# A change to a kernel

A Trainium2 kernel in raw Bass for eight cores. Each change is traced through the code before it is run; then its result is given, and at the end why.

## The inputs

From the reference program:

~~~python
kernel_name = 'mk_recurrent_d1_jaxref_r8_241f96'
_drawn_inputs = setup_inputs
def setup_inputs(seed: int=0):
    np.random.seed(seed)
    _w = jnp.asarray
    def _L0_attn_setup():
        import jax, jax.numpy as jnp
        import numpy as np
        H = 512
        D = H // 4
        key = jax.random.key(seed)
        k1, k2, k3, k4, k5 = jax.random.split(key, 5)
        x = jax.random.normal(k1, (4, 512, H), dtype=jnp.float32)
        s_in = 1.0 / np.sqrt(H)
        Wqkv = jax.random.normal(k2, (H, 3 * D), dtype=jnp.float32) * s_in
        bqkv = jax.random.normal(k3, (3 * D,), dtype=jnp.float32) * 0.01
        Wo = jax.random.normal(k4, (D, H), dtype=jnp.float32) * (1.0 / np.sqrt(D))
        bo = jax.random.normal(k5, (H,), dtype=jnp.float32) * 0.01
        return {'x': x, 'Wqkv': Wqkv, 'bqkv': bqkv, 'Wo': Wo, 'bo': bo}
    _L0_attn_in = _L0_attn_setup()
    def _L0_ffn_setup():
        import jax, jax.numpy as jnp
        import numpy as np
        H = 512
        I = 1792
        G = 128
        def dequant(q, s, g=G):
            O, In = q.shape
            return (q.reshape(O, In // g, g).astype(s.dtype) * s[:, :, None]).reshape(O, In)
        key = jax.random.key(seed)
        ks = jax.random.split(key, 7)
        x = jax.random.normal(ks[0], (2, 256, H), dtype=jnp.float32)
        def mk_qlinear(kq, ksc, out_d, in_d):
            q = jax.random.randint(kq, (out_d, in_d), -8, 8, dtype=jnp.int32)
            s = jax.random.uniform(ksc, (out_d, in_d // G), dtype=jnp.float32, minval=0.005, maxval=0.02)
            return (q, s)
        gate_q, gate_s = mk_qlinear(ks[1], ks[2], I, H)
        up_q, up_s = mk_qlinear(ks[3], ks[4], I, H)
        down_q, down_s = mk_qlinear(ks[5], ks[6], H, I)
        return {'x': x, 'gate_q': gate_q, 'gate_s': gate_s, 'up_q': up_q, 'up_s': up_s, 'down_q': down_q, 'down_s': down_s}
    _L0_ffn_in = _L0_ffn_setup()
    _d = {'L0_attn_x': _L0_attn_in['x'], 'L0_attn_Wqkv': _L0_attn_in['Wqkv'], 'L0_attn_bqkv': _L0_attn_in['bqkv'], 'L0_attn_Wo': _L0_attn_in['Wo'], 'L0_attn_bo': _L0_attn_in['bo'], 'L0_ffn_gate_q': _L0_ffn_in['gate_q'], 'L0_ffn_gate_s': _L0_ffn_in['gate_s'], 'L0_ffn_up_q': _L0_ffn_in['up_q'], 'L0_ffn_up_s': _L0_ffn_in['up_s'], 'L0_ffn_down_q': _L0_ffn_in['down_q'], 'L0_ffn_down_s': _L0_ffn_in['down_s']}
    _x0 = _d['L0_attn_x']
    _d['L0_attn_x'] = jax.random.normal(jax.random.fold_in(jax.random.key(seed), 1), (1, 2048, 512), dtype=_x0.dtype)
    del _x0
    return _d
def setup_inputs(seed=0):
    import zlib
    import numpy as np
    out = dict(_drawn_inputs(seed))
    spreads = {}
    factors = {'L0_attn_bo': 2.688}
    for name, (base, spread) in spreads.items():
        noise = np.random.default_rng([zlib.crc32(name.encode()), seed]).standard_normal(out[name].shape)
        drawn = base * np.exp(spread * noise) if base else spread * noise
        out[name] = jnp.asarray(drawn.astype(out[name].dtype))
    for name, factor in factors.items():
        out[name] = (out[name] * factor).astype(out[name].dtype)
    return out
~~~

## The kernel

This version passes the check below. Parts that the changes do not touch are left out, as marked.

~~~python
from contextlib import ExitStack
import concourse.bass as bass
from concourse import mybir
F32 = mybir.dt.float32
F16 = mybir.dt.float16
BF16 = mybir.dt.bfloat16
I32 = mybir.dt.int32
ALU = mybir.AluOpType
ACT = mybir.ActivationFunctionType
AX_X = mybir.AxisListType.X
AX_XY = mybir.AxisListType.XY
CORES = 8
P = 128
ROWS = 2048
OWN = ROWS // CORES
HID = 512
D = HID // 4
INNER = 1792
LN_EPS = 1e-5
HT = HID // P
OT = INNER // P
RT = ROWS // P
QT = OWN // P
BANK = 512
GROUPS = ((0, 2), (2, 4), (4, 8), (8, 12), (12, 16))
NG = len(GROUPS)
# ... lines 27 to 29 left out
PAIRS = OT // 2
GATE_AT = 0
UP_AT = GATE_AT + OT * HT
DOWN_AT = UP_AT + OT * HT
BO_AT = DOWN_AT + HT * OT
# ... lines 35 to 44 left out
INVERSE_BITS = float((127 + 127) << 23)
SPLITS = ((0, 0), (0, 1), (1, 0))
POOL_LAST, DVE_LAST = (0, 1), (2, 3)
P_RING = 4
S_RING = 5
PV_LAG = 4
H_RING = 3
Y_RING = 4
# ... lines 53 to 58 stand in the diff
    def down(tile):
        return [("y", tile, j) for j in range(HT)]
    steps = []
    for u in range(PAIRS):
        gu = gate_up(u)
        if u == 0:
            steps.append(gu)
        elif u == 1:
            steps.append(gu + down(0) + down(1))
# ... lines 68 to 95 stand in the diff
    return kind != "y" and tile in POOL_ADDS and at == HT - 1
def both_added(tile):
# ... lines 98 to 104 stand in the diff
        gate16 = sb("gate16", [P, HT, INNER], F16)
        up16 = sb("up16", [P, HT, INNER], F16)
        down16 = sb("down16", [P, OT, HID], F16)
        cols = sb("cols", [P, COLUMNS], F32)
        gate_col = cols[:, GATE_AT:UP_AT].rearrange("p (o g) -> p o g", g=HT)
        up_col = cols[:, UP_AT:DOWN_AT].rearrange("p (o g) -> p o g", g=HT)
        down_col = cols[:, DOWN_AT:BO_AT].rearrange("p (j t) -> p j t", t=OT)
        bo_col = cols[:, BO_AT:BQKV_AT]
        bqkv_col = cols[:, BQKV_AT:COLUMNS]
        gate_dq = sb("gate_dq", [P, OT, HT], F32)
        up_dq = sb("up_dq", [P, OT, HT], F32)
        down_dq = sb("down_dq", [P, HT, OT], F32)
# ... lines 117 to 121 left out
        ident = sb("ident", [P, P], F32)
# ... lines 123 to 132 left out
        unfit = sb("unfit", [P, 4], F32)
# ... lines 134 to 138 left out
        xnT = sb("xnT", [P, 2, HT, ROWS], F16)
        bn6 = sb("bn6", [P, RT, 6], F32)
        mean_var = sb("mean_var", [P, RT, 2], F32)
        var_eps = sb("var_eps", [P, RT], F32)
        minus_mean = sb("minus_mean", [P, RT], F32)
        minus_half = sb("minus_half", [P, RT], F32)
        x_add = sb("x_add", [P, RT], F32)
# ... lines 146 to 152 stand in the diff
        q16 = sb("q16", [P, 2, OWN], F16)
        k16 = sb("k16", [P, 2, ROWS], F16)
        v16 = sb("v16", [P, 2, RT, D + 1], F16)
        max_parts = sb("max_parts", [P, QT, NG], F32)
        max_col = sb("max_col", [P, QT], F32)
        max_less = sb("max_less", [P, QT], F32)
        neg_max = sb("neg_max", [P, OWN], F16)
        p16 = sb("p16", [P, P_RING, 2, 2, OWN], F16)
# ... lines 161 to 165 left out
        g32 = sb("g32", [P, G_RING, 2, OWN], F32)
        u32 = sb("u32", [P, G_RING, 2, OWN], F32)
        silu32 = sb("silu32", [P, 2, OWN], F32)
        h32 = sb("h32", [P, 2, 2, OWN], F32)
        h16 = sb("h16", [P, H_RING, 2, 2, OWN], F16)
        y_part = sb("y_part", [P, Y_RING, HT, OWN], F32)
        bank = [ctx.enter_context(nc.psum_tensor(f"bank{b}", [P, BANK], F32)) for b in range(8)]
        k_ps, v_ps, max_ps, q_ps = bank[2], bank[3], bank[4:6], bank[6]
# ... lines 174 to 179 stand in the diff
            rstd_ready xn_ready xn_act_ready xn_transposed xn_hi_ready xn_lo_ready q_product
            k_product v_product q32_ready k32_ready q_hi_ready q_lo_ready
# ... lines 182 to 189 stand in the diff
        def drained(item):
            if drained_by_vector(item):
                return s["dve_drained"], DVE_ITEMS.index(item) + 1
            return s["act_drained"], ACT_ITEMS.index(item) + 1
        def produced(item):
            return s["ffn_product"], FFN_ITEMS.index(item) // 2 + 1
        def ffn_out(item):
            pair, half = divmod(FFN_ITEMS.index(item), 2)
            held = ffn_ps[(pair - AHEAD) % F_RING]
            if pair < AHEAD:
                held = bank[7] if pair % 2 == 0 else bank[6] if pair < EARLY else bank[5]
            return held[:, half * OWN:(half + 1) * OWN]
        def silu_of(u):
# ... lines 203 to 208 stand in the diff
            return bank[xT_at(t)].rearrange("p (i r) -> p i r", r=P)
        def early(pair):
            return FFN_ITEMS[2 * pair:2 * pair + 2]
        def tiles_of(c):
            return range(*GROUPS[c])
        def rows_of(c):
            return slice(GROUPS[c][0] * P, GROUPS[c][1] * P)
# ... lines 216 to 219 left out
        outv = outT.rearrange("(j p) r -> p j r", p=P)
        block = ctx.enter_context(nc.Block())
        @block.sync
        def _(sp):
            xv = x.rearrange("(t p) h -> p t h", p=P)
            for c in range(NG):
                t0, t1 = GROUPS[c]
# ... lines 227 to 232 stand in the diff
            sp.wait_ge(s["out_stored"], 16 * (1 + len(DVE_LAST)))
        @block.gpsimd
        def _(pool):
            nc.gpsimd.memset(ones16[:], 1.0).then_inc(s["ones_ready"], 1)
            nc.gpsimd.memset(ones_rows[:], 1.0).then_inc(s["ones_ready"], 1)
            nc.gpsimd.memset(ident[:], 0.0).then_inc(s["ident_zeroed"], 1)
            nc.gpsimd.memset(shift_up[:], float(2 ** SHIFT_EXP)).then_inc(s["consts_ready"], 1)
# ... lines 240 to 246 left out
            nc.gpsimd.memset(ysum[:], 0.0).then_inc(s["ysum_zeroed"], 1)
# ... lines 248 to 252 left out
            def scale_w(m):
                part = slice(m * D, (m + 1) * D)
                pool.wait_ge(s["fit_ready"], 1)
                nc.gpsimd.tensor_scalar(wqkv32[:, :, part], wqkv32[:, :, part], fit[:, 0:1], 0.0,
                                        ALU.mult, ALU.add).then_inc(s["w_scaled"], 1)
            def w_lo(m, n):
# ... lines 259 to 261 left out
                nc.gpsimd.tensor_tensor(wqkv16[:, 1, :, part], wqkv32[:, :, part],
                                        wqkv16[:, 0, :, part], ALU.subtract).then_inc(s["wqv_ready"], 1)
# ... lines 264 to 290 left out
            def add_y(tile):
                js = [j for j in range(HT) if not drained_by_vector(("y", tile, j))]
                pool.wait_ge(*drained(("y", tile, js[-1])))
                if tile == 0:
                    pool.wait_ge(s["ysum_zeroed"], 1)
                else:
                    pool.wait_ge(s["y_added"], tile)
                nc.gpsimd.tensor_tensor(ysum[:, js[0]:], ysum[:, js[0]:],
                                        y_part[:, tile % Y_RING, js[0]:], ALU.add
                                        ).then_inc(s["y_added"], 1)
            def h_lo(u):
                pool.wait_ge(s["h_hi_ready"], u + 1)
                nc.gpsimd.tensor_tensor(h16[:, u % H_RING, 1], h32[:, u % 2], h16[:, u % H_RING, 0],
                                        ALU.subtract).then_inc(s["h_lo_ready"], 1)
            def add_gate_up(tile):
                for n, (kind, dst) in enumerate((("g", g32), ("u", u32))):
                    pool.wait_ge(*drained((kind, tile, HT - 1)))
                    pool.wait_ge(*drained((kind, tile, HT - 2)))
                    nc.gpsimd.tensor_tensor(dst[:, tile // 2 % G_RING, tile % 2, :],
                                            dst[:, tile // 2 % G_RING, tile % 2, :],
                                            y_part[:, tile % Y_RING, n, :], ALU.add
                                            ).then_inc(s["gu_added"], 1)
# ... lines 313 to 340 left out
            for u in range(MAIN, len(FFN_STEPS)):
                if u == MAIN:
                    add_gate_up(FIRST_Y)
                if u < PAIRS:
                    h_lo(u - 1)
# ... lines 346 to 352 stand in the diff
            pool.wait_ge(s["final_silu"], j1)
            pool.wait_ge(s["attn_stored"], j1)
            nc.gpsimd.tensor_tensor(ysum[:, j0:j1], ysum[:, j0:j1], attnT[:, j0:j1], ALU.mult
                                    ).then_inc(s["final_pool_scaled"], 1)
            pool.wait_ge(s["final_pool_scaled"], 1)
            nc.gpsimd.tensor_tensor(x_res[:, j0:j1], ysum[:, j0:j1], x_res[:, j0:j1], ALU.add
                                    ).then_inc(s["final_pool_ready"], 1)
        @block.scalar
        def _(act):
            act.dma_start(wqkv32[:], wqkv.rearrange("(i p) f -> p i f", p=P)
                          ).then_inc(s["weights_landed"], 16)
            act.dma_start(cols[:], columns).then_inc(s["scales_landed"], 16)
# ... lines 365 to 369 left out
            def w_hi(m):
                part = slice(m * D, (m + 1) * D)
                if m == 1:
                    nc.scalar.activation(wqkv16[:, 0, :, part], wqkv32[:, :, part], ACT.Copy,
                                         scale=fit[:, 0:1]).then_inc(s["w_hi_ready"], 1)
# ... lines 375 to 378 left out
            def store_q():
                act.wait_ge(s["q_product"], 1)
                args = dict(scale=qkv_unscale[:, 0:1], bias=bqkv_sc[:, 0:1])
# ... lines 382 to 385 left out
            def store_k_hi(c):
                act.wait_ge(s["k_product"], c + 1)
                nc.scalar.activation(k16[:, 0, rows_of(c)], k_ps[:, 0:width(c)], ACT.Identity,
                                     scale=qkv_unscale[:, 0:1], bias=bqkv_sc[:, 1:2]
                                     ).then_inc(s["k_hi_ready"], 1)
            def store_k32(c):
                if c >= 2:
                    act.wait_ge(s["k_lo_ready"], c - 1)
                nc.scalar.activation(k32[:, c % 2, 0:width(c)], k_ps[:, 0:width(c)], ACT.Identity,
                                     scale=qkv_unscale[:, 0:1], bias=bqkv_sc[:, 1:2]
                                     ).then_inc(s["k32_ready"], 1)
            def store_v(c):
                act.wait_ge(s["v_product"], c + 1)
                nc.scalar.activation(v16[:, 0, GROUPS[c][0]:GROUPS[c][1], 0:D],
                                     v_ps[:, 0:width(c)].rearrange("p (t d) -> p t d", d=D), ACT.Copy,
                                     scale=qkv_unscale[:, 0:1]).then_inc(s["v_hi_ready"], 1)
            def normalise(t):
                act.wait_ge(s["rstd_ready"], group_of(t) + 1)
                nc.scalar.activation(x_rows[:, t, :], x_rows[:, t, :], ACT.Identity,
                                     scale=x_mul[:, t:t + 1], bias=x_add[:, t:t + 1]
                                     ).then_inc(s["xn_act_ready"], 1)
            def drain(item):
                kind, tile, at = item
                act.wait_ge(*produced(item))
                if kind == "y":
                    if tile >= Y_RING:
                        act.wait_ge(s["y_added"], tile - Y_RING + 1)
                    if tile in POOL_ADDS:
                        act.wait_ge(s["gu_added"], both_added(tile))
                    dst, scale = y_part[:, tile % Y_RING, at, :], down_dq[:, at, tile:tile + 1]
                elif added_by_pool(item):
                    if tile >= Y_RING:
                        act.wait_ge(s["y_added"], tile - Y_RING + 1)
                    dst, scale = ((y_part[:, tile % Y_RING, 0, :], gate_dq) if kind == "g" else
                                  (y_part[:, tile % Y_RING, 1, :], up_dq))
                    scale = scale[:, tile, at:at + 1]
                else:
                    if tile // 2 >= G_RING:
                        act.wait_ge(s["h_ready"], tile // 2 - G_RING + 1)
                    dst = (g32 if kind == "g" else u32)[:, tile // 2 % G_RING, tile % 2, :]
                    scale = (gate_dq if kind == "g" else up_dq)[:, tile, at:at + 1]
# ... lines 427 to 440 left out
            def h_hi(u):
                act.wait_ge(s["h_ready"], u + 1)
                if u >= H_RING:
                    act.wait_ge(*produced(("y", 2 * (u - H_RING) + 1, HT - 1)))
                nc.scalar.activation(h16[:, u % H_RING, 0], h32[:, u % 2], ACT.Copy
                                     ).then_inc(s["h_hi_ready"], 1)
# ... lines 447 to 510 left out
            def store_attention(j):
                act.wait_ge(s["attn_product"], j + 1)
                src = (tail_ps, o_ps)[j // 2][:, (j % 2) * OWN:(j % 2 + 1) * OWN]
                nc.scalar.activation(attnT[:, j, :], src, ACT.Identity, scale=attn_unscale[:, 0:1],
                                     bias=bo_col[:, j:j + 1]).then_inc(s["attn_stored"], 1)
            u_last = PAIRS - 1
            def last_silu(b):
                act.wait_ge(*drained(("g", 2 * u_last + b, HT - 1)))
                act.wait_ge(s["h_ready"], u_last)
                nc.scalar.activation(silu_of(u_last)[:, b], g32[:, u_last % G_RING, b], ACT.Silu
                                     ).then_inc(s["silu_done"], 1)
            def last_h_hi(b):
                act.wait_ge(s["h_ready"], u_last + b + 1)
                act.wait_ge(*produced(("y", 2 * (u_last - H_RING) + 1, HT - 1)))
                nc.scalar.activation(h16[:, u_last % H_RING, 0, b], h32[:, u_last % 2, b], ACT.Copy
                                     ).then_inc(s["h_hi_ready"], 1)
            for u in range(MAIN, len(FFN_STEPS)):
                for n, item in enumerate(i for i in FFN_STEPS[u] if not drained_by_vector(i)):
                    if n == 2 and u < PAIRS:
# ... lines 530 to 552 stand in the diff
        @block.vector
        def _(dve):
            small = [0]
            def chain(op):
                small[0] += 1
                op.then_inc(s["dve_small"], 1)
                dve.wait_ge(s["dve_small"], small[0])
# ... lines 560 to 566 left out
            def moments(c):
                dve.wait_ge(s["stats_ready"], c + 1)
                for t in tiles_of(c):
                    last = nc.vector.bn_aggr(mean_var[:, t, :], bn6[:, t, :])
                last.then_inc(s["moments_ready"], 1)
# ... lines 572 to 589 left out
            def split_v(c):
                dve.wait_ge(s["v_hi_ready"], c + 1)
                t0, t1 = GROUPS[c]
                nc.vector.scalar_tensor_tensor(v16[:, 1, t0:t1, 0:D],
                                               v_ps[:, 0:width(c)].rearrange("p (t d) -> p t d", d=D),
                                               qkv_unscale[:, 0:1], v16[:, 0, t0:t1, 0:D],
                                               ALU.mult, ALU.subtract).then_inc(s["v_lo_ready"], 1)
# ... lines 597 to 602 left out
            def reduce_scores(c):
                for qt in range(QT):
                    item = c * QT + qt
                    dve.wait_ge(s["max_product"], item + 1)
                    nc.vector.reduce_max(max_parts[:, qt, c:c + 1], max_ps[item % 2][:, 0:width(c)], AX_X
                                         ).then_inc(s["max_reduced"], 1)
# ... lines 609 to 635 stand in the diff
                    dve.wait_ge(s["gu_added"], both_added(2 * u))
                if 2 * u + 1 in POOL_ADDS:
                    dve.wait_ge(s["gu_added"], both_added(2 * u + 1))
                else:
                    dve.wait_ge(*drained(("u", 2 * u + 1, HT - 1)))
                if u >= 2:
                    dve.wait_ge(s["h_lo_ready"], u - 1)
                nc.vector.tensor_tensor(h32[:, u % 2], silu_of(u), u32[:, u % G_RING], ALU.mult
                                        ).then_inc(s["h_ready"], 1)
# ... lines 645 to 663 left out
            nc.vector.reduce_max(row_max[:], turned_ps[0:4, :], AX_X).then_inc(s["row_max_ready"], 1)
# ... lines 665 to 676 left out
            powers_of_two(slice(0, 3)).then_inc(s["fit_ready"], 1)
# ... lines 678 to 720 left out
            dve.wait_ge(s["max_reduced"], NG * QT)
            nc.vector.reduce_max(max_col[:], max_parts[:], AX_X).then_inc(s["max_done"], 1)
            dve.wait_ge(s["max_done"], 1)
            nc.vector.tensor_scalar(max_less[:], max_col[:], shift_less[:, 0:1], -(2.0 ** -SHIFT_EXP),
                                    ALU.subtract, ALU.mult).then_inc(s["max_moved"], 1)
            dve.wait_ge(s["max_moved"], 1)
            for qt in range(QT):
                last = nc.vector.tensor_scalar(neg_max[:, qt * P:(qt + 1) * P], ident[:],
                                               max_less[:, qt:qt + 1], None, ALU.mult)
            last.then_inc(s["shift_ready"], 1)
            def fit_wo():
                dve.wait_ge(s["wo_absmax_spread"], 1)
                chain(nc.vector.tensor_copy(bound[:, 3:4], spread_ps[:, 0:1]))
                powers_of_two(slice(3, 4)).then_inc(s["wo_fit_ready"], 1)
                dve.wait_ge(s["wo_fit_ready"], 1)
                chain(nc.vector.tensor_scalar(unfit[:, 3:4].bitcast(I32), fit[:, 3:4].bitcast(I32), -1.0,
                                              INVERSE_BITS, ALU.mult, ALU.add))
                nc.vector.tensor_tensor(attn_unscale[:], unfit[:, 3:4], unfit[:, 1:2], ALU.mult)
            def wo_lo():
# ... lines 740 to 745 stand in the diff
            split_v(4)
            for kp in range(KP):
                if kp < 3:
                    accumulate_early(13 + kp)
                dve.wait_ge(s["p_hi_ready"], kp + 1)
                dve.wait_ge(s["exp_done"], kp + 1)
                nc.vector.tensor_tensor(p16[:, kp % P_RING, 1], scores_of(kp),
                                        p16[:, kp % P_RING, 0], ALU.subtract
                                        ).then_inc(s["p_lo_ready"], 1)
# ... lines 755 to 764 stand in the diff
                nc.vector.reciprocal(inv_sum[:], sums[:, :, D]).then_inc(s["sum_inverted"], 1)
                dve.wait_ge(s["sum_inverted"], 1)
                for qt in range(QT):
                    last = nc.vector.tensor_scalar(o_norm[:, qt, :], sums[:, qt, 0:D],
                                                   inv_sum[:, qt:qt + 1], None, ALU.mult)
                last.then_inc(s["o_scaled"], 1)
            def split_o():
                dve.wait_ge(s["o_hi_ready"], 1)
# ... lines 773 to 783 stand in the diff
                dve.wait_ge(*drained(("u", 2 * u_last + b, HT - 1)))
                dve.wait_ge(s["h_lo_ready"], u_last - 1)
                nc.vector.tensor_tensor(h32[:, u_last % 2, b], silu_of(u_last)[:, b], u32[:, u_last % G_RING, b],
                                        ALU.mult).then_inc(s["h_ready"], 1)
            def last_h_lo(b):
                dve.wait_ge(s["h_hi_ready"], u_last + b + 1)
                nc.vector.tensor_tensor(h16[:, u_last % H_RING, 1, b], h32[:, u_last % 2, b],
                                        h16[:, u_last % H_RING, 0, b], ALU.subtract
                                        ).then_inc(s["last_h_lo_ready"], 1)
            for u in range(MAIN, len(FFN_STEPS)):
                for n, item in enumerate(i for i in FFN_STEPS[u] if drained_by_vector(i)):
                    if u == MAIN and n == 5:
                        normalise_o()
                    if n == (4 if u == MAIN else 3) and u < PAIRS:
# ... lines 798 to 821 stand in the diff
            def transpose_xn(t):
                if t in ACT_NORMALISES:
                    pe.wait_ge(s["xn_act_ready"], ACT_NORMALISES.index(t) + 1)
                else:
                    pe.wait_ge(s["xn_ready"], POOL_NORMALISES.index(t) + 1)
# ... lines 827 to 829 left out
                for i in range(HT):
                    last = nc.tensor.transpose(bank[xT_at(t)][:, i * P:(i + 1) * P],
                                               x_rows[:, t, i * P:(i + 1) * P], ident[:])
                last.then_inc(s["xn_transposed"], 1)
# ... lines 834 to 842 left out
                nc.tensor.matmul(spread_ps, ones_rows[:], row_diag[:], start=True, stop=True
                                 ).then_inc(s["absmax_spread"], 1)
            def turn_wo_absmax():
                pe.wait_ge(s["max_reduced"], QT * NG)
# ... lines 847 to 854 stand in the diff
                for i in range(HT):
                    for w, a in SPLITS:
                        last = nc.tensor.matmul(out, wqkv16[:, w, i, w0:w0 + D], xnT[:, a, i, rows],
                                                start=(i == 0 and (w, a) == (0, 0)),
                                                stop=(i == HT - 1 and (w, a) == (1, 0)))
                return last
            def project_q():
                pe.wait_ge(s["wqv_ready"], 1)
                project(q_ps[:, 0:OWN], 0, slice(0, OWN)).then_inc(s["q_product"], 1)
# ... lines 864 to 870 left out
            def project_v(c, tiles):
# ... lines 872 to 876 left out
                for t in tiles:
                    n = t - GROUPS[c][0]
                    for i in range(HT):
                        for a, w in SPLITS:
                            last = nc.tensor.matmul(v_ps[:, n * D:(n + 1) * D],
# ... lines 882 to 885 left out
                if tiles[-1] == GROUPS[c][1] - 1:
                    last.then_inc(s["v_product"], 1)
            def max_scores(c):
# ... lines 889 to 892 left out
                for qt in range(QT):
                    item = c * QT + qt
                    if item >= 2:
                        pe.wait_ge(s["max_reduced"], item - 1)
# ... lines 897 to 899 left out
            def wait_for_pair(pair):
                for item in FFN_ITEMS[2 * pair:2 * pair + 2]:
                    pe.wait_ge(*drained(item))
            def ffn_product(item):
                kind, tile, at = item
                n = FFN_ITEMS.index(item)
                pair = n // 2
                if n % 2 == 0:
# ... lines 908 to 913 left out
                    elif pair == EARLY + 1:
                        pe.wait_ge(s["max_reduced"], QT * NG)
# ... lines 916 to 920 left out
                            pe.wait_ge(s["gate_rest_landed"], 16)
                            pe.wait_ge(s["up_rest_landed"], 16)
                        pe.wait_ge(s["p_lo_ready"], KP - S_RING + 1 + pair - AHEAD)
# ... lines 924 to 933 stand in the diff
                    if kind == "y":
                        w = down16[:, tile, at * P:(at + 1) * P]
                        moving = h16[:, tile // 2 % H_RING, part, tile % 2, :]
                    else:
                        w = (gate16 if kind == "g" else up16)[:, at, tile * P:(tile + 1) * P]
                        moving = xnT[:, part, at, 0:OWN]
# ... lines 940 to 945 stand in the diff
            pe.wait_ge(s["ones_ready"], 2)
            keep_busy(WARM)
            pe.wait_ge(s["ident_ready"], 1)
# ... lines 949 to 993 left out
            def scores(kp):
                if kp == 0:
                    pe.wait_ge(s["k_lo_ready"], NG)
# ... lines 997 to 999 left out
                if kp == 4:
                    pe.wait_ge(s["max_reduced"], QT * NG)
# ... lines 1002 to 1009 left out
            def subtract_maximum(kp):
# ... lines 1011 to 1013 left out
                for b in range(2):
                    last = nc.tensor.matmul(score_ps[kp % S_RING][:, b * OWN:(b + 1) * OWN], shift_up[:],
                                            neg_max[:], start=False, stop=(b == 1))
                last.then_inc(s["score_product"], 1)
            def weighted_values(kp):
                if kp == 0:
                    pe.wait_ge(s["v_ones_ready"], 2)
                    pe.wait_ge(s["v_lo_ready"], NG)
                    wait_for_pair(EARLY - 1)
                pe.wait_ge(s["p_lo_ready"], kp + 1)
                for b in range(2):
                    for qt in range(QT):
                        for n, (w, a) in enumerate(SPLITS):
                            last = nc.tensor.matmul(o_ps[:, qt * (D + 1):(qt + 1) * (D + 1)],
# ... lines 1028 to 1032 left out
                last.then_inc(s["pv_product"], 1)
            def transpose_o():
                pe.wait_ge(s["o_scaled"], 1)
                wait_for_pair(AHEAD - 2)
                for qt in range(QT):
                    last = nc.tensor.transpose(tail_ps[:, qt * P:(qt + 1) * P], o_norm[:, qt, :], ident[:])
                last.then_inc(s["o_transposed"], 1)
            def attention_out():
                pe.wait_ge(s["wo_ready"], 1)
                pe.wait_ge(s["o_lo_ready"], 1)
                for j in range(HT):
                    out = (tail_ps, o_ps)[j // 2][:, (j % 2) * OWN:(j % 2 + 1) * OWN]
                    for n, (a, b) in enumerate(SPLITS):
                        last = nc.tensor.matmul(out, wo16[:, a, j * P:(j + 1) * P], o16[:, b, :],
                                                start=(n == 0), stop=(n == 2))
                    last.then_inc(s["attn_product"], 1)
            for kp in range(3):
                scores(kp)
                early_product(10 + kp)
            for kp in range(KP):
                if kp >= 3:
# ... lines 1054 to 1059 stand in the diff
                if kp >= KP - 3:
                    early_product(EARLY + kp - (KP - 3))
                if kp == PV_LAG:
                    spread_wo_absmax()
# ... lines 1064 to 1066 left out
            for kp in range(KP - PV_LAG, KP):
# ... lines 1068 to 1070 left out
                if kp < KP - 1:
                    ffn_product(FFN_ITEMS[made])
                    ffn_product(FFN_ITEMS[made + 1])
                    made += 2
            for n, item in enumerate(FFN_ITEMS):
                if n >= made:
                    ffn_product(item)
                if n == 2 * AHEAD + 17:
# ... lines 1079 to 1084 stand in the diff
    import concourse.bacc as bacc
    from concourse.bass_utils import run_bass_kernel_spmd
    def columns(a, width):
        a = np.asarray(a).reshape(-1, P, width)
# ... lines 1089 to 1102 left out
    for core in range(CORES):
        r0 = core * OWN
        own_first = np.concatenate([x[r0:], x[:r0]])
        maps.append({"x": np.ascontiguousarray(own_first),
                     "xT": np.ascontiguousarray(x[r0:r0 + OWN].T), **shared})
# ... lines 1108 to 1115 stand in the diff
~~~

## The check

Each version is built for the chip and then run in the instruction-level simulator with its race detector on. The run must end, and the outputs must be finite and agree with the reference within bounds. A version can fail by a data race, a semaphore race, a deadlock, NaN or inf, wrong values, a read of memory that it has not written, or a refusal by the build. The simulator fills memory that was never written with NaN and refuses most reads of bytes that still belong to an earlier tile.

## Change 1, to the kernel above

~~~diff
--- before.py
+++ after.py
@@ -53,6 +53,10 @@
 G_RING = 3
 F_RING = 5
 WARM = 80
+WHOLE_FROM = 8
+WHOLE = OT - WHOLE_FROM
+DOWN_EXP = 10
+DOWN_BITS = float((127 + DOWN_EXP + 127) << 23)
 def ffn_items():
     def gate_up(u):
         return [(kind, 2 * u + b, g) for b in range(2) for g in range(HT) for kind in "gu"]
@@ -68,28 +72,22 @@
         elif u == 2:
             steps.append(gu)
         else:
-            ys = down(2 * u - 4) + down(2 * u - 3)
-            if u < PAIRS - 1:
-                steps.append([item for n in range(HT) for item in gu[4 * n:4 * n + 4] + ys[2 * n:2 * n + 2]])
-            else:
-                steps.append(gu[:4] + ys[:2] + gu[4:8] + ys[2:4] + gu[8:] + ys[4:])
-    steps.append(down(OT - 4) + down(OT - 3))
-    last = down(OT - 2) + down(OT - 1)
-    last.sort(key=lambda item: item[2] // 2)
-    steps.append(last)
+            ys = [item for tile in (2 * u - 4, 2 * u - 3) if tile < WHOLE_FROM for item in down(tile)]
+            steps.append([item for n in range(HT) for item in gu[4 * n:4 * n + 4] + ys[2 * n:2 * n + 2]])
     return steps
 FFN_STEPS = ffn_items()
 FFN_ITEMS = [item for step in FFN_STEPS for item in step]
-APART_Y = (9, 10, 11, 12)
 FIRST_Y = 4
 EARLY = FIRST_Y * HT
 POOL_ADDS = (0, 1, 2, 4, 5)
 AHEAD = EARLY + HT
 MAIN = 2
+SCALE_AT = {MAIN: (2, 8), MAIN + 1: (5, 10), MAIN + 2: (5,)}
+SCALE_ORDER = [(u, n) for u in SCALE_AT for n in SCALE_AT[u]]
 def drained_by_vector(item):
     kind, tile, at = item
     if kind == "y":
-        return tile == OT - 1 or (tile in APART_Y and at < 2)
+        return False
     return 0 < at < (HT - 1 if tile in POOL_ADDS else HT)
 def added_by_pool(item):
     kind, tile, at = item
@@ -98,7 +96,7 @@
     return 2 * POOL_ADDS.index(tile) + 2
 DVE_ITEMS = [i for i in FFN_ITEMS if drained_by_vector(i)]
 ACT_ITEMS = [i for i in FFN_ITEMS if not drained_by_vector(i)]
-def build(nc, x, xT, wqkv, wo, columns, gate_q, up_q, down_q, outT):
+def build(nc, x, xT, wqkv, wo, columns, gate_q, up_q, down_q, down_rows, outT):
     with ExitStack() as ctx:
         def sb(name, shape, dt, scope=ctx):
             return scope.enter_context(nc.sbuf_tensor(name, shape, dt))
@@ -146,7 +144,15 @@
         x_mul = sb("x_mul", [P, RT], F32)
         attnT = sb("attnT", [P, HT, OWN], F32)
         ysum = sb("ysum", [P, HT, OWN], F32)
-        ysum_apart = sb("ysum_apart", [P, 2, OWN], F32)
+        down_max = sb("down_max", [P, HT], F32)
+        down_fit = sb("down_fit", [P, HT], F32)
+        down_unfit = sb("down_unfit", [P, HT], F32)
+        y_scale = sb("y_scale", [P, HT], F32)
+        down_sc = sb("down_sc", [P, WHOLE, HT], F32)
+        rows_hi = sb("rows_hi", [WHOLE * HT, P], BF16)
+        rows_lo = sb("rows_lo", [WHOLE * HT, P], F16)
+        down_hi = sb("down_hi", [P, WHOLE, HID], BF16)
+        down_lo = sb("down_lo", [P, WHOLE, HID], F16)
         x_res = sb("x_res", [P, HT, OWN], F32)
         q32 = sb("q32", [P, OWN], F32)
         k32 = sb("k32", [P, 2, BANK], F32)
@@ -174,6 +180,7 @@
         score_ps, o_ps, tail_ps = bank[0:S_RING], bank[6], bank[7]
         turned_ps, spread_ps = bank[5][:, 0:P], bank[5][:, P:P + 4]
         ffn_ps, silu_ps = (bank[3], bank[4], bank[0], bank[1], bank[2]), bank[5]
+        y_ps, rows_ps, last_ps = bank[6:8], bank[5][0:WHOLE * HT, 2 * P:3 * P], bank[4]
         names = """weights_landed wo_landed scales_landed residual_landed gate_landed up_landed gate_rest_landed up_rest_landed
             down_landed out_stored ident_zeroed ident_ready ones_ready v_ones_ready consts_ready absmax_ready absmax_turned row_max_ready row_diag_ready absmax_spread wo_absmax_ready wo_absmax_turned wo_max_ready wo_absmax_spread fit_ready wo_fit_ready w_scaled w_hi_ready wk_ready wqv_ready
             wo_hi_ready wo_ready qkv_scales_ready scales_ready stats_ready moments_ready var_ready mul_ready half_ready
@@ -182,8 +189,8 @@
             k_hi_ready k_lo_ready v_hi_ready v_lo_ready max_product max_reduced max_done max_moved
             shift_ready score_product exp_done p_hi_ready p_lo_ready pv_product
             sum_inverted o_scaled o_transposed o_hi_ready o_lo_ready
-            attn_product attn_stored last_h_lo_ready dve_small ysum_zeroed ffn_product dve_drained act_drained
-            gu_added y_joined silu_done h_ready h_hi_ready h_lo_ready y_added final_silu final_scaled
+            attn_product attn_stored last_h_lo_ready down_scaled down_turned rows_hi_ready rows_lo_ready rows_hi_stored rows_lo_stored down_hi_landed down_lo_landed down_lo_made down_hi_made whole_product y_done y_joined dve_small ysum_zeroed ffn_product dve_drained act_drained
+            gu_added silu_done h_ready h_hi_ready h_lo_ready y_added final_silu final_scaled
             final_ready final_pool_scaled final_pool_ready""".split()
         s = {n: ctx.enter_context(nc.semaphore(n)) for n in names}
         x_landed = [ctx.enter_context(nc.semaphore(f"x_landed_{c}")) for c in range(NG)]
@@ -203,6 +210,8 @@
             return silu_ps.rearrange("p (b r) -> p b r", r=OWN) if u else silu32[:]
         def scores_of(kp):
             return score_ps[kp % S_RING].rearrange("p (k q) -> p k q", q=OWN)
+        def last_silu_at(j):
+            return ysum[:, j, :] if j in POOL_LAST else last_ps[:, (j % 2) * OWN:(j % 2 + 1) * OWN]
         def xT_at(t):
             return (0, 1, 7)[t % 3] if t < GROUPS[3][0] else t % 2
         def xT_ps(t):
@@ -227,6 +236,18 @@
                 sp.dma_start(x_rows[:, t0:t1, :], xv[:, t0:t1, :]).then_inc(x_landed[c], 16)
             sp.dma_start(wo32[:], wo).then_inc(s["wo_landed"], 16)
             sp.dma_start(x_res[:], xT.rearrange("(j p) r -> p j r", p=P)).then_inc(s["residual_landed"], 16)
+            sp.wait_ge(s["rows_hi_ready"], 1)
+            sp.dma_start(down_rows[0].bitcast(BF16), rows_hi[:]).then_inc(s["rows_hi_stored"], 16)
+            sp.wait_ge(s["rows_lo_ready"], 1)
+            sp.dma_start(down_rows[1], rows_lo[:]).then_inc(s["rows_lo_stored"], 16)
+            sp.wait_ge(s["rows_hi_stored"], 16)
+            sp.dma_start(down_hi[:].rearrange("p t h -> p (t h)"),
+                         down_rows[0].bitcast(BF16).rearrange("k p -> (k p)").partition_broadcast(P)
+                         ).then_inc(s["down_hi_landed"], 16)
+            sp.wait_ge(s["rows_lo_stored"], 16)
+            sp.dma_start(down_lo[:].rearrange("p t h -> p (t h)"),
+                         down_rows[1].rearrange("k p -> (k p)").partition_broadcast(P)
+                         ).then_inc(s["down_lo_landed"], 16)
             for n, j in enumerate(DVE_LAST):
                 sp.wait_ge(s["final_ready"], n + 1)
                 sp.dma_start(outv[:, j, :], x_res[:, j, :]).then_inc(s["out_stored"], 16)
@@ -346,7 +367,7 @@
                 if u == MAIN:
                     add_gate_up(FIRST_Y + 1)
                 for tile in (2 * u - 4, 2 * u - 3):
-                    if u > MAIN and not drained_by_vector(("y", tile, HT - 1)):
+                    if u > MAIN and tile < WHOLE_FROM:
                         add_y(tile)
             pool.wait_ge(s["residual_landed"], 16)
             j0, j1 = POOL_LAST[0], POOL_LAST[-1] + 1
@@ -530,23 +551,18 @@
                         silu(u - 1)
                     if n == 6 and u < PAIRS:
                         h_hi(u - 1)
-                    if n == 8 and u == u_last:
-                        last_silu(0)
-                    if n == 2 and u == u_last + 1:
-                        last_h_hi(1)
+                    if n % 3 == 1 and u == MAIN + 2:
+                        store_attention(n // 3)
                     drain(item)
                 if u == MAIN:
                     o_hi()
-                if u == u_last:
-                    last_h_hi(0)
-                    last_silu(1)
-                if u == u_last + 1:
-                    for j in range(HT - 1):
-                        store_attention(j)
-            store_attention(HT - 1)
+            h_hi(u_last - 1)
+            for b in range(2):
+                last_silu(b)
+                last_h_hi(b)
             for j in range(HT):
-                act.wait_ge(*drained(("y", OT - 1, j)))
-                nc.scalar.activation(ysum[:, j, :], ysum[:, j, :], ACT.Silu).then_inc(s["final_silu"], 1)
+                act.wait_ge(s["y_joined"], j + 1)
+                nc.scalar.activation(last_silu_at(j), ysum[:, j, :], ACT.Silu).then_inc(s["final_silu"], 1)
             j0, j1 = POOL_LAST[0], POOL_LAST[-1] + 1
             act.wait_ge(s["final_pool_ready"], 1)
             act.dma_start(outv[:, j0:j1, :], x_res[:, j0:j1, :]).then_inc(s["out_stored"], 16)
@@ -609,27 +625,42 @@
             def accumulate(item):
                 kind, tile, at = item
                 dve.wait_ge(*produced(item))
-                if kind == "y":
-                    scale = down_dq[:, at, tile:tile + 1]
-                    if tile in APART_Y and at < 2:
-                        dst = ysum_apart[:, at, :]
-                        if tile == APART_Y[0]:
-                            nc.vector.tensor_scalar(dst, ffn_out(item), scale, None, ALU.mult
-                                                    ).then_inc(s["dve_drained"], 1)
-                            return
-                        dve.wait_ge(*drained(("y", APART_Y[APART_Y.index(tile) - 1], at)))
-                    else:
-                        dst = ysum[:, at, :]
-                        if at < 2:
-                            dve.wait_ge(s["y_joined"], 1)
-                        else:
-                            dve.wait_ge(s["y_added"], tile)
-                else:
-                    dve.wait_ge(*drained((kind, tile, at - 1)))
-                    dst = (g32 if kind == "g" else u32)[:, tile // 2 % G_RING, tile % 2, :]
-                    scale = (gate_dq if kind == "g" else up_dq)[:, tile, at:at + 1]
+                dve.wait_ge(*drained((kind, tile, at - 1)))
+                dst = (g32 if kind == "g" else u32)[:, tile // 2 % G_RING, tile % 2, :]
+                scale = (gate_dq if kind == "g" else up_dq)[:, tile, at:at + 1]
                 nc.vector.scalar_tensor_tensor(dst, ffn_out(item), scale, dst, ALU.mult, ALU.add
                                                ).then_inc(s["dve_drained"], 1)
+            def scale_down():
+                chain(nc.vector.reduce_max(down_max[:], down_col, AX_X, apply_absolute_value=True))
+                chain(nc.vector.tensor_scalar(down_max[:], down_max[:], 2.0 ** -60, None, ALU.max))
+                chain(nc.vector.tensor_scalar(down_fit[:].bitcast(I32), down_max[:].bitcast(I32),
+                                              0x7F800000, None, ALU.bitwise_and))
+                chain(nc.vector.tensor_scalar(down_fit[:].bitcast(I32), down_fit[:].bitcast(I32), -1.0,
+                                              DOWN_BITS, ALU.mult, ALU.add))
+                for j in range(HT):
+                    last = nc.vector.tensor_scalar(down_sc[:, :, j], down_col[:, j, WHOLE_FROM:],
+                                                   down_fit[:, j:j + 1], None, ALU.mult)
+                last.then_inc(s["down_scaled"], 1)
+                chain(nc.vector.tensor_scalar(down_unfit[:].bitcast(I32), down_fit[:].bitcast(I32), -1.0,
+                                              INVERSE_BITS, ALU.mult, ALU.add))
+                nc.vector.tensor_scalar(y_scale[:], down_unfit[:], unfit[:, 2:3], None, ALU.mult)
+            def split_rows():
+                dve.wait_ge(s["down_turned"], 1)
+                nc.vector.tensor_copy(rows_hi[:], rows_ps).then_inc(s["rows_hi_ready"], 1)
+                dve.wait_ge(s["rows_hi_ready"], 1)
+                nc.vector.tensor_tensor(rows_lo[:], rows_ps, rows_hi[:], ALU.subtract
+                                        ).then_inc(s["rows_lo_ready"], 1)
+            def scale_whole(tile):
+                n = tile - WHOLE_FROM
+                if n == 0:
+                    dve.wait_ge(s["down_landed"], 16)
+                    dve.wait_ge(s["down_hi_landed"], 16)
+                    dve.wait_ge(s["down_lo_landed"], 16)
+                nc.vector.tensor_tensor(down_lo[:, n, :], down16[:, tile, :], down_lo[:, n, :], ALU.mult
+                                        ).then_inc(s["down_lo_made"], 1)
+                dve.wait_ge(s["down_lo_made"], n + 1)
+                nc.vector.tensor_tensor(down16[:, tile, :], down16[:, tile, :], down_hi[:, n, :], ALU.mult
+                                        ).then_inc(s["down_hi_made"], 1)
             def make_h(u):
                 dve.wait_ge(s["silu_done"], u + 1)
                 if 2 * u in POOL_ADDS:
@@ -740,6 +771,7 @@
                 dve.wait_ge(s["wo_hi_ready"], 1)
                 nc.vector.scalar_tensor_tensor(wo16[:, 1, :], wo32[:], fit[:, 3:4], wo16[:, 0, :],
                                                ALU.mult, ALU.subtract).then_inc(s["wo_ready"], 1)
+            scale_down()
             accumulate_early(9)
             accumulate_early(10)
             make_h(0)
@@ -755,10 +787,14 @@
                 if kp == 0:
                     dve.wait_ge(s["wo_absmax_turned"], 1)
                     nc.vector.reduce_max(wo_max[:], turned_ps[0:1, :], AX_X).then_inc(s["wo_max_ready"], 1)
+                if kp == 1:
+                    split_rows()
                 if kp == 3:
                     fit_wo()
                 if kp == 6:
                     wo_lo()
+                if kp == 7:
+                    scale_whole(WHOLE_FROM)
             def normalise_o():
                 sums = o_ps[:, 0:QT * (D + 1)].rearrange("p (q e) -> p q e", e=D + 1)
                 dve.wait_ge(s["pv_product"], KP)
@@ -773,11 +809,12 @@
                 nc.vector.scalar_tensor_tensor(o16[:, 1, :], tail_ps[:, 0:OWN], bqkv_sc[:, 2:3],
                                                o16[:, 0, :], ALU.add, ALU.subtract
                                                ).then_inc(s["o_lo_ready"], 1)
-            def join_y():
-                dve.wait_ge(s["y_added"], APART_Y[0])
-                dve.wait_ge(*drained(("y", APART_Y[-1], 1)))
-                nc.vector.tensor_tensor(ysum[:, 0:2], ysum[:, 0:2], ysum_apart[:], ALU.add
-                                        ).then_inc(s["y_joined"], 1)
+            def join_y(j):
+                dve.wait_ge(s["y_added"], WHOLE_FROM)
+                dve.wait_ge(s["y_done"], j // 2 + 1)
+                nc.vector.scalar_tensor_tensor(ysum[:, j, :], y_ps[j // 2][:, (j % 2) * OWN:(j % 2 + 1) * OWN],
+                                               y_scale[:, j:j + 1], ysum[:, j, :], ALU.mult, ALU.add
+                                               ).then_inc(s["y_joined"], 1)
             u_last = PAIRS - 1
             def make_last_h(b):
                 dve.wait_ge(s["silu_done"], u_last + b + 1)
@@ -798,24 +835,24 @@
                         make_h(u - 1)
                     if u == MAIN + 1 and n == 0:
                         split_o()
-                    if u == u_last and n == 9:
+                    if u == u_last and n == 8:
                         make_last_h(0)
-                    if u == u_last + 1 and n == 2:
-                        last_h_lo(1)
                     accumulate(item)
-                    if item == ("y", APART_Y[-1], 1):
-                        join_y()
-                if u == u_last:
-                    last_h_lo(0)
-                    make_last_h(1)
+                    if n in SCALE_AT.get(u, ()):
+                        scale_whole(SCALE_ORDER.index((u, n)) + WHOLE_FROM + 1)
+            last_h_lo(0)
+            make_last_h(1)
+            last_h_lo(1)
+            for j in range(HT):
+                join_y(j)
             for n, j in enumerate(DVE_LAST):
                 dve.wait_ge(s["final_silu"], j + 1)
                 dve.wait_ge(s["attn_stored"], j + 1)
-                nc.vector.tensor_tensor(ysum[:, j, :], ysum[:, j, :], attnT[:, j, :], ALU.mult
+                nc.vector.tensor_tensor(last_silu_at(j), last_silu_at(j), attnT[:, j, :], ALU.mult
                                         ).then_inc(s["final_scaled"], 1)
                 dve.wait_ge(s["residual_landed"], 16)
                 dve.wait_ge(s["final_scaled"], n + 1)
-                nc.vector.tensor_tensor(x_res[:, j, :], ysum[:, j, :], x_res[:, j, :], ALU.add
+                nc.vector.tensor_tensor(x_res[:, j, :], last_silu_at(j), x_res[:, j, :], ALU.add
                                         ).then_inc(s["final_ready"], 1)
         @block.tensor
         def _(pe):
@@ -847,8 +884,14 @@
                 pe.wait_ge(s["wo_absmax_ready"], 1)
                 nc.tensor.transpose(turned_ps[0:1, :], absmax[:, 4:5], ident[:]
                                     ).then_inc(s["wo_absmax_turned"], 1)
+            def turn_down():
+                pe.wait_ge(s["down_scaled"], 1)
+                pe.wait_ge(s["max_reduced"], QT * NG)
+                nc.tensor.transpose(rows_ps, down_sc[:].rearrange("p t j -> p (t j)"), ident[:]
+                                    ).then_inc(s["down_turned"], 1)
             def spread_wo_absmax():
                 pe.wait_ge(s["wo_max_ready"], 1)
+                pe.wait_ge(s["rows_lo_ready"], 1)
                 nc.tensor.matmul(spread_ps[:, 0:1], ones_rows[0:1, :], wo_max[:], start=True, stop=True
                                  ).then_inc(s["wo_absmax_spread"], 1)
             def project(out, w0, rows):
@@ -924,10 +967,7 @@
                     else:
                         wait_for_pair(pair - F_RING)
                 if kind == "y":
-                    if tile // 2 == PAIRS - 1:
-                        pe.wait_ge(s["last_h_lo_ready"], tile % 2 + 1)
-                    else:
-                        pe.wait_ge(s["h_lo_ready"], tile // 2 + 1)
+                    pe.wait_ge(s["h_lo_ready"], tile // 2 + 1)
                     if tile == 0 and at == 0:
                         pe.wait_ge(s["down_landed"], 16)
                 for part in range(2):
@@ -940,6 +980,25 @@
                     last = nc.tensor.matmul(ffn_out(item), w, moving, start=(part == 0), stop=(part == 1))
                 if n % 2:
                     last.then_inc(s["ffn_product"], 1)
+            def whole_down(tile, j):
+                if tile == WHOLE_FROM and j == 0:
+                    pe.wait_ge(s["attn_stored"], HT)
+                if j == 0:
+                    if tile // 2 == PAIRS - 1:
+                        pe.wait_ge(s["last_h_lo_ready"], tile % 2 + 1)
+                    else:
+                        pe.wait_ge(s["h_lo_ready"], tile // 2 + 1)
+                    pe.wait_ge(s["down_hi_made"], tile - WHOLE_FROM + 1)
+                columns = slice(j * P, (j + 1) * P)
+                parts = ((down16[:, tile, columns], 0), (down16[:, tile, columns], 1),
+                         (down_lo[:, tile - WHOLE_FROM, columns], 0))
+                for n, (w, a) in enumerate(parts):
+                    last = nc.tensor.matmul(y_ps[j // 2][:, (j % 2) * OWN:(j % 2 + 1) * OWN], w,
+                                            h16[:, tile // 2 % H_RING, a, tile % 2, :],
+                                            start=(tile == WHOLE_FROM and j % 2 == 0 and n == 0),
+                                            stop=(tile == OT - 1 and j % 2 == 1 and n == 2))
+                if tile == OT - 1 and j % 2 == 1:
+                    last.then_inc(s["y_done"], 1)
             def early_product(pair):
                 for item in early(pair):
                     ffn_product(item)
@@ -1054,6 +1113,7 @@
                     scores(kp)
                 subtract_maximum(kp)
                 if kp == 0:
+                    turn_down()
                     turn_wo_absmax()
                 if kp < 3:
                     early_product(13 + kp)
@@ -1079,6 +1139,16 @@
                     transpose_o()
                 if n == 2 * AHEAD + 27:
                     attention_out()
+                left = len(FFN_ITEMS) - 1 - n
+                if left < 16 and n % 2:
+                    whole_down(WHOLE_FROM + 1 - left // 8, HT - 1 - left // 2 % HT)
+            for tile in range(WHOLE_FROM + 2, OT - 2):
+                for j in range(HT):
+                    whole_down(tile, j)
+            for half in range(2):
+                for tile in (OT - 2, OT - 1):
+                    for j in (2 * half, 2 * half + 1):
+                        whole_down(tile, j)
 def kernel(L0_attn_x, L0_attn_Wqkv, L0_attn_bqkv, L0_attn_Wo, L0_attn_bo, L0_ffn_gate_q,
            L0_ffn_gate_s, L0_ffn_up_q, L0_ffn_up_s, L0_ffn_down_q, L0_ffn_down_s):
     import numpy as np
@@ -1108,8 +1178,9 @@
     nc = bacc.Bacc("TRN2", target_bir_lowering=False, num_devices=CORES)
     args = [nc.dram_tensor(name, a.shape, mybir.dt.from_np(a.dtype), kind="ExternalInput").ap()
             for name, a in maps[0].items()]
+    down_rows = nc.dram_tensor("down_rows", (2, WHOLE * HT, P), F16, kind="Internal").ap()
     out = nc.dram_tensor("outT", (HID, OWN), F32, kind="ExternalOutput").ap()
-    build(nc, *args, out)
+    build(nc, *args, down_rows, out)
     result = run_bass_kernel_spmd(nc, maps, core_ids=list(range(CORES)))
     rows = [np.asarray(result.results[core]["outT"]).T for core in range(CORES)]
     return np.concatenate(rows)[None]
~~~

### Trace

1. The hunks, in order.
- Constants: WHOLE_FROM=8, WHOLE=6, DOWN_EXP=10, DOWN_BITS.
- Item list: y items of tiles 8 to 13 leave FFN_ITEMS. SCALE_AT and SCALE_ORDER are new. `drained_by_vector` is false for y.
- `build` takes down_rows. SBUF loses ysum_apart and gains down_max, down_fit, down_unfit, y_scale, down_sc, rows_hi/lo, down_hi/lo.
- PSUM names: y_ps (banks 6, 7), rows_ps (bank 5), last_ps (bank 4). New semaphores, and `last_silu_at`.
- SP: two stores to DRAM and two broadcast loads.
- Pool: `add_y` only for tiles below 8.
- ACT: `store_attention` moves to step 4; the last silu/h_hi move to the end; the final silu waits on y_joined.
- DVE: scale_down, split_rows, scale_whole, a new join_y, a new tail.
- PE: turn_down, one more wait in spread_wo_absmax, whole_down and its loops.
- Host: an Internal DRAM tensor.

2. Item list. Step 0 has 16 items, step 1 has 16+8=24, step 2 has 16, steps 3, 4 and 5 have 24 each (y tiles 2 to 7), and step 6 has 16. The total is 112+32=144. Prefix: 16, 40, 56, 80, 104, 128, 144. AHEAD=20 pairs is 40 items, which matches MAIN=2. There are seven steps, so `range(MAIN, len(FFN_STEPS))` is u=2..6.

3. scale_down. Scales below 0.02 have a biased exponent of at most 121, so down_fit bits are (264-121)<<23, that is 2^16. Multiples of 2^23 are exact in the fp32 ALU. Scaled values lie below 2^11, and times 8 they stay under the F16 limit. down_unfit is 2^-16. Each dependent step is inside `chain`. y_scale is read by join_y only after later waited DVE work. Does y_scale hold the right h factor? `unfit[:, 2:3]` and the making of down_dq are left out, so this stays open.

4. The row turn. down_sc is [128, 24] in order (t j), rows_ps is [24, 128] in bank 5. Flattened, row t*4+j column p is t*512 + j*128 + p, the layout of down_hi [P, 6, 512]. The size 3072 agrees. Could PE write bank 5 while DVE reads rows_ps? turn_down and turn_wo_absmax are both issued at kp=0. split_rows runs at kp=1, after DVE passed `dve.wait_ge(s["wo_absmax_turned"], 1)`. PE's next bank 5 write waits on `rows_lo_ready`. PE matmuls complete in program order, as the Trainium skill's TensorE page states, so the first turn is done too. Closed.

5. SP. Each broadcast load waits for 16 on its own store's semaphore, and each landing has its own semaphore, so DRAM is ordered. DVE waits for both landings and `down_landed` when n==0. PE had already waited for down_landed at pair 16 (kp=5).

6. scale_whole arithmetic. down_lo[n] is multiplied by the untouched down16 tile, then `dve.wait_ge(s["down_lo_made"], n + 1)`, then down16 is multiplied by down_hi. A bf16 scale of 8 bits times a q of at most 3 significant bits fits F16's 11 bits, and -8 only shifts. The write-after-read is ordered by the wait, provided that the count at tile n is n+1. That holds only if the tiles come as 8, 9, 10, 11, 12, 13 with none missing.

7. Are all six calls made? The first, tile 8, is at kp=7. The rest hang on `if n in SCALE_AT.get(u, ())`, where n enumerates the DVE items of step u. SCALE_ORDER is (2,2), (2,8), (3,5), (3,10), (4,5), giving tiles 9, 10, 11, 12, 13.
- Step 2 holds gate/up of tiles 4 and 5. Both are in `POOL_ADDS = (0, 1, 2, 4, 5)`, so `0 < at < HT - 1` leaves at = 1 and 2. That is 2 tiles × 2 kinds × 2 = 8 items, n = 0..7. Index 8 does not occur.
- Step 3 holds tiles 6 and 7, neither in POOL_ADDS: 2 × 2 × 3 = 12 items, n = 0..11. Indices 5 and 10 occur.
- Step 4 likewise has 12 items, so 5 occurs.
So (2,8) is never reached and scale_whole(10) is never issued.

8. Check of the count in step 7. Step 2 is `steps.append(gu)` with 16 items and no y items. ACT takes at = 0 and 3, 8 items, and its `n == 6` trigger fits that. 8+8=16, so DVE really has 8. The printed loop calls scale_whole nowhere else.

9. Consequence. down_lo_made is incremented only in scale_whole. Values: tile 8 gives 1 (waits for 1), tile 9 gives 2 (waits for 2). The next call is tile 11 at u=3, n=5, with n=11-8=3: its multiply raises the semaphore to 3, and DVE then waits for 4. Only DVE itself could raise it further, and it is stopped at that wait. DVE never resumes; ACT, Pool and PE then wait on dve_drained and h_ready.

10. Is the point reached? Before it, DVE needs split_o at u=3, n=0, which waits for ACT's o_hi at the end of step 2; that placement is unchanged. PE's transpose_o is at n=57 and attention_out at n=67, neither dependent on tile 10. whole_down first comes at n=129. Nothing new blocks earlier, so DVE arrives at the wait.

11. The remaining places, briefly. The interleave: left=14 gives (8,0), left=8 gives (8,3), left=6 gives (9,0), left=0 gives (9,3). Start is set for tile 8 with even j, so odd j finds clear bits and overwrites. Banks 6 and 7 are guarded by `attn_stored` 4. store_attention at step 4 uses n=1, 4, 7, 10 of 12 ACT items, so all four are issued. Step 6 has four ACT items; silu(5) fires at n=2 and h_hi(5) is issued after the loop. PE would also wait for `down_hi_made` 6 at tile 13, with only five calls issued.

12. Space. About 13 KB per partition is added and 2 KB removed. Several allocations, x_rows among them, are left out, so the total cannot be formed.

13. Weighing. The self-wait of DVE at tile 11 is certain on every schedule and comes before any output. A refusal over space and the unseen scale factor remain open but have no printed support. The forecast is a deadlock on `down_lo_made` at value 3 against 4.

Verdict before the run: it deadlocks (chance of passing: 3 in 100).

### Result

The version deadlocked.

~~~text
DeadlockException: Deadlock detected!
simulate(): machine quiescent with 7 timeline(s) still parked — deadlock:
  Core 0: DVE waits for an instruction of its own.
  Core 0: DVE is stuck at I-965 (TensorTensor, kernel.py:662): down_lo_made (Sem182) is 3 and must be >= 4. DVE I-981 (TensorTensor, kernel.py:659) would add 1, but comes 11 instructions after this wait, on the same engine; 1 more instruction would add to it.
  Core 0: PE is stuck at I-2126 (EventSemaphore, just before kernel.py:980): dve_drained (Sem190) is 32 and must be >= 33. DVE I-968 (TensorScalarPtr, kernel.py:631) would add 1, but comes 2 instructions after I-965, where DVE is stuck; 41 more instructions would add to it.
  Core 0: PL is stuck at I-211 (TensorTensor, kernel.py:324): h_hi_ready (Sem195) is 3 and must be >= 4. ACT I-505 (Activation, kernel.py:466) would add 1, but comes 17 instructions after I-475, where ACT is stuck; 4 more instructions would add to it.
  Core 0: ACT is stuck at I-475 (EventSemaphore, just before kernel.py:448): ffn_product (Sem189) is 40 and must be >= 41. PE I-2130 (Matmult, kernel.py:980) would add 1, but comes 4 instructions after I-2126, where PE is stuck; 31 more instructions would add to it.
  Core 0: SP is stuck at I-68 (DMACopy, kernel.py:253): final_ready (Sem200) is 0 and must be >= 1. DVE I-1139 (TensorTensor, kernel.py:855) would add 1, but comes 112 instructions after I-965, where DVE is stuck; 1 more instruction would add to it.
~~~

## Trying a fix

Steps 7 to 9 found this. Step 2 has eight DVE items, so `(2, 8)` never fires; `scale_whole(10)` is missing, and tile 11 leaves `down_lo_made` at 3 under its wait for 4. DVE I-965 parks there, and the other timelines follow. Index 7, the last, supplies the call.

~~~diff
--- before.py
+++ after.py
@@ -83,5 +83,5 @@
 AHEAD = EARLY + HT
 MAIN = 2
-SCALE_AT = {MAIN: (2, 8), MAIN + 1: (5, 10), MAIN + 2: (5,)}
+SCALE_AT = {MAIN: (2, 7), MAIN + 1: (5, 10), MAIN + 2: (5,)}
 SCALE_ORDER = [(u, n) for u in SCALE_AT for n in SCALE_AT[u]]
 def drained_by_vector(item):
~~~

The five listed places now all occur, so with tile 8 the calls run 8 to 13 in order and both counts reach 6, as `whole_down` needs. No allocation or semaphore is added. The recounted tail closes: `h_ready` reaches 8 and `y_added` 8 before the joins. The remaining risks lie behind the first fault: the scale held in `unfit[:, 2:3]`, rounding, and a race in the new PSUM uses. They weigh less than the repaired count. Chance of passing: 88 in 100.

The patched version failed with a data race.

~~~text
PsumBankConflict: PSUM bank conflict (core 0): DVE READ(bank4) and the earlier Activation WRITE(bank4) both use PSUM bank 4, partitions 0-31, and nothing orders them: the earlier instruction is Activation instruction #156 and engine DVE is only synchronized with Activation instructions through #155. Two engines may not access one 2048-byte PSUM bank within the same 32-partition quadrant at the same time, reads included and whether or not their bytes overlap (here partitions 0-127 on Activation and 0-127 on DVE): the bank is one single-ported RAM per partition and the hardware does not arbitrate. On trn2 the NEFF runs to completion and NRT reports TRAINIUM_NC_ERROR_TYPE_PSUM_COLLISION (NRT_EXEC_COMPLETED_WITH_ERR, code 1004), a colliding read can return corrupted data and a colliding Activation or DVE write is mostly dropped; measured for every pairing of a PE write, an Activation read or write and a DVE read or write in one block, clean across quadrants and across banks. Order the two with a semaphore wait, or put them on different banks. (neuron-cc's scheduler fences such pairs, in 
~~~

### A second try, on top of the first

The first fault is gone: DVE no longer parks on `down_lo_made`, and a race that the deadlock hid now shows. The message sets a DVE read of bank 4 against Activation write #156, with DVE synchronized only through #155. That is likely the final pair, since unprinted lines also number ACT's instructions. `last_silu_at`, new in the change, puts j=2 and j=3 in the two halves of `last_ps`, bank 4. DVE waits `final_silu` for 3 and multiplies j=2, while ACT may be writing j=3 after `y_joined` 4. Disjoint columns do not help; the bank is the unit. A repair must order the two or separate their banks. Banks 3 and 4 serve: by `y_joined`, both have been drained for the last time, and PE writes neither again. A wait for `final_silu` 4 would also order them, but would hold j=2 for j=3.

~~~diff
--- before.py
+++ after.py
@@ -181,5 +181,5 @@
         turned_ps, spread_ps = bank[5][:, 0:P], bank[5][:, P:P + 4]
         ffn_ps, silu_ps = (bank[3], bank[4], bank[0], bank[1], bank[2]), bank[5]
-        y_ps, rows_ps, last_ps = bank[6:8], bank[5][0:WHOLE * HT, 2 * P:3 * P], bank[4]
+        y_ps, rows_ps, last_ps = bank[6:8], bank[5][0:WHOLE * HT, 2 * P:3 * P], bank[3:5]
         names = """weights_landed wo_landed scales_landed residual_landed gate_landed up_landed gate_rest_landed up_rest_landed
             down_landed out_stored ident_zeroed ident_ready ones_ready v_ones_ready consts_ready absmax_ready absmax_turned row_max_ready row_diag_ready absmax_spread wo_absmax_ready wo_absmax_turned wo_max_ready wo_absmax_spread fit_ready wo_fit_ready w_scaled w_hi_ready wk_ready wqv_ready
@@ -212,5 +212,5 @@
             return score_ps[kp % S_RING].rearrange("p (k q) -> p k q", q=OWN)
         def last_silu_at(j):
-            return ysum[:, j, :] if j in POOL_LAST else last_ps[:, (j % 2) * OWN:(j % 2 + 1) * OWN]
+            return ysum[:, j, :] if j in POOL_LAST else last_ps[j % 2][:, 0:OWN]
         def xT_at(t):
             return (0, 1, 7)[t % 3] if t < GROUPS[3][0] else t % 2
~~~

j=2 now lives in bank 3 and j=3 in bank 4, so ACT writes j=3 while DVE works on another bank. The last FFN pairs, 70 and 71, use banks 3 and 4; DVE and ACT drain them before the joins and final silus. In the tail, `y_done` and `h_ready` order banks 5, 6 and 7. No space or count changes. What remains is mostly the unseen scale factor and the final values, together with the uncertain identity of write #156. Chance of passing: 88 in 100.

The patched version passed the check.

The run confirms the two patches together, in the simulator and not on a chip. The second cures the bank conflict: the final silus of j=2 and j=3 now lie in banks 3 and 4, with no wait added and nothing of the change given up. Reading write #156 as the final silu of j=3 rested on unprinted lines; the race's disappearance supports it. The second try says that DVE and ACT drain pairs 70 and 71, but those pairs hold the gate and up items of tile 13 at 2 and 3, which `drained_by_vector` gives to DVE alone; the ordering it drew from them stands. No other place to mend shows in the printed lines.

## Why change 1 failed

The first rule comes from the code: an in-order engine waits for a count that only its own later instructions add. Before the change there was no `scale_whole`, and so no wait on `down_lo_made`. A chip would hang too: VectorE's queue is strict FIFO, as the Trainium skill's PSUM page states.

The second fault stood behind that hang. By the same page, two engines may not access one PSUM bank within one 32-partition quadrant at the same time, even at disjoint columns. Waits that order each column's own data, as `final_silu` does, leave the other column's write free. Before the change the final Silu and multiply worked in `ysum`, in SBUF, where no bank rule applied.

The trace in hindsight. The forecast of a deadlock was right, and steps 7 to 9 decided it. Step 10's claim that DVE reaches the wait is confirmed.

The last sentence of step 9 names the wrong counts for two engines: the message has PE waiting on `dve_drained`, but ACT on `ffn_product` and Pool on `h_hi_ready`, and no engine on `h_ready`. The forecast does not rest on it.

Step 3 gives `down_fit` as 2^16 throughout. That holds where the largest scale that `scale_down` reduces is at least 2^-6; where it is smaller, `down_fit` is 2^17 or more and `down_unfit` shrinks to match. The bound of 2^11 holds either way.

The trace listed `last_ps` (bank 4) in step 1 but never tested it: ACT's final Silu for j = 3 beside DVE's multiply of j = 2 in one bank. The run after the first try reported a conflict in that bank, and the patched version, which gives each j its own bank, passes.

Step 12's space doubt is settled by the build having run. Step 3's factor, resting on left-out lines, is settled by the patched version's pass with the same `scale_down`.

To carry over. When work is triggered by a position in a filtered list, count that list for each step and confirm every trigger occurs, above all where a following wait on the same engine expects a count derived from the tile number. When a buffer moves from SBUF to PSUM, check its accesses again by bank and 32-partition quadrant, and not by column.
